# A change to a kernel

A Trainium2 kernel in raw Bass. Each change is traced through the code before it is run; then its result is given, and at the end why.

## The inputs

From the reference program:

~~~python
kernel_name = 'mk_audio_tower_d1_tok_audfeat256_r4_e2b839'
~~~

The reference program's inputs, by name, type and shape:

~~~text
x: float32 [64, 1, 10240]
L0_tok_conv0_w: float32 [128, 1, 10]
L0_tok_conv0_b: float32 [128]
L0_tok_conv1_w: float32 [128, 128, 8]
L0_tok_conv1_b: float32 [128]
L0_tok_conv2_w: float32 [128, 128, 4]
L0_tok_conv2_b: float32 [128]
L0_tok_conv3_w: float32 [128, 128, 4]
L0_tok_conv3_b: float32 [128]
L0_tok_n0_w: float32 [128]
L0_tok_n0_b: float32 [128]
L0_tok_n1_w: float32 [128]
L0_tok_n1_b: float32 [128]
L0_tok_n2_w: float32 [128]
L0_tok_n2_b: float32 [128]
L0_tok_n3_w: float32 [128]
L0_tok_n3_b: float32 [128]
L0_tok_n4_w: float32 [128]
L0_tok_n4_b: float32 [128]
L0_tok_mlp_w1: float32 [128, 512]
L0_tok_mlp_b1: float32 [512]
L0_tok_mlp_w2: float32 [512, 512]
L0_tok_mlp_b2: float32 [512]
L0_tok_mlp_w3: float32 [512, 1]
L0_tok_mlp_b3: float32 [1]
L0_attn_Wq: float32 [64, 64]
L0_attn_bq: float32 [64]
L0_attn_Wk: float32 [64, 64]
L0_attn_bk: float32 [64]
L0_attn_Wv: float32 [64, 64]
L0_attn_bv: float32 [64]
L0_ffn_route_id: int32 [64]
L0_ffn_Wi: float32 [128, 64]
L0_ffn_bi: float32 [128]
L0_ffn_Wr: float32 [2, 16, 128, 128]
L0_ffn_br: float32 [2, 16, 128]
L0_ffn_Ws: float32 [2, 1, 128, 128]
L0_ffn_bs: float32 [2, 1, 128]
L0_ffn_Wo: float32 [64, 128]
L0_ffn_bo: float32 [64]
~~~

## The kernel

This version passes the check below. Parts that the changes do not touch are left out, as marked.

~~~python
import math
from contextlib import ExitStack
import concourse.bass as bass
from concourse import mybir
F32 = mybir.dt.float32
F32R = mybir.dt.float32r
BF16 = mybir.dt.bfloat16
I32 = mybir.dt.int32
ALU = mybir.AluOpType
ACT = mybir.ActivationFunctionType
AX = mybir.AxisListType
P = 128
B = 64
# ... lines 14 to 19 left out
GS = 4
NG = B // GS
# ... lines 22 to 26 left out
NTAP = K0 + 1
# ... lines 28 to 33 left out
BW = STR0 * (BLK - 1) + K0
# ... lines 35 to 39 left out
DM = 512
KC = DM // P
# ... lines 42 to 45 left out
D = 64
# ... lines 47 to 50 left out
W = 2
SLOTS = 4
ROW1, ROW2, ROW3 = 0, 4, 6
NTILE = 7
def conv_tiles(g):
    return ([(1, s) for s in range(4)] if g < NG else []) + ([(3, 0)] if 0 <= g - 2 < NG else []) + \
        ([(2, 0), (2, 1)] if 0 <= g - 1 < NG else [])
def norm_tiles(g):
    return ([(2, 0), (2, 1)] if 0 <= g - 2 < NG else []) + \
        ([(1, s) for s in range(4)] if 0 <= g - 1 < NG else []) + ([(3, 0)] if 0 <= g - 3 < NG else [])
VROWS = 32
# ... lines 62 to 64 left out
LAST = NG + 2
FULL = conv_tiles(LOOP_FROM)
FULLN = norm_tiles(LOOP_FROM)
def before(g, tiles, full_from):
# ... lines 69 to 71 left out
def convs_before(g):
    return before(g, conv_tiles, 2)
def norms_before(g):
    return before(g, norm_tiles, 3)
# ... lines 76 to 91 left out
def has(g, what):
    if not isinstance(g, int):
        return True
    return {"conv1": g < NG, "conv2": 0 <= g - 1 < NG, "conv3": 0 <= g - 2 < NG, "next": g + 1 < NG,
            "batch": 0 <= g - 1 and g <= LAST}[what]
def tiles_of(g, tiles, full):
# ... lines 98 to 104 stand in the diff
BOTH_SECOND = (("A0", [P, 2, 2, 4, T1 + 2], F32R), ("Y1", [P, 2, GS, T1], F32), ("Fp0", [P, 2, DM], F32R),
               ("sq1", [P, 4, T1], F32))
CONV_SECOND = (("A1", [P, 2, 2, GS, T2 + 2], F32R), ("A2", [P, 2, 2, GS, T3 + 2], F32R), ("N", [P, NRING, T1], F32),
               ("AF", [P, NRING, T1], F32), ("Y23", [P, 2, 3, T1], F32), ("sq23", [P, 4, T1], F32))
# ... lines 109 to 111 left out
SET_ROWS = (("S", [P, SR, 2, CH], F32R), ("ps", [P, 3, CH], F32))
PROLOGUE = (("S0", [P, SR0, 2, CH], F32R), ("Gs", [NTAP, NTAP], F32), ("shifts", [NTAP, SHIFT + BW + 1], F32),
            ("last", [NTAP, BW + 1], F32), ("c0", [P, NTAP], F32), ("c0c", [P, NTAP], F32),
            ("onesC", [P, P], F32), ("w0", [RROWS, 2, P], F32), ("w0k", [RROWS, 4], F32), ("w0m", [RROWS, 2], F32),
# ... lines 116 to 123 stand in the diff
TAIL_EARLY_SECOND = (("wx", [P, 2, NE, EW], F32), ("wsh", [P, 2, EW], F32), ("wattn", [P, 3, P], F32),
                     ("bv", [P, 2, P], F32), ("bo", [P, D], F32), ("wi", [P, P], F32), ("wo", [P, D], F32),
                     ("LG", [B, T3], F32), ("csT", [P, B, 2], F32), ("WM", [P, SLOTS, GS, D], F32),
                     ("FT", [P, W, GS, P], F32), ("st", [P, SLOTS, 3, GS, 6], F32), ("mv", [P, SLOTS, 3, GS, 2], F32),
                     ("sd", [P, SLOTS, 3, 2, GS], F32), ("Xn", [P, SLOTS, 2, P], F32), ("H0", [P, SLOTS, GS, D], F32),
# ... lines 129 to 135 stand in the diff
    sb = {}
    def lay(at, table):
        for name, shape, dt in table:
            sb[name] = at.enter_context(nc.sbuf_tensor(name, shape, dt))
    def skip(at, name, size):
        at.enter_context(nc.sbuf_tensor(name, [P, size // 4], F32))
    with ExitStack() as at:
        lay(at, FRONT)
        skip(at, "gap3", FIRST_FREE * GS * T3 * 4 - row_bytes(FRONT))
        lay(at, SETS)
    lay(base, BASE)
    with ExitStack() as at:
        lay(at, SET_ROWS)
    with ExitStack() as at:
        for table in (BOTH_FIRST, CONV_FIRST):
# ... lines 151 to 158 left out
    with ExitStack() as at:
        lay(at, TAIL_LATE_FIRST)
        skip(at, "gap0", row_bytes(BOTH_FIRST) - row_bytes(TAIL_LATE_FIRST))
# ... lines 162 to 167 left out
def pull(steps, n):
    for _ in range(n):
        next(steps, None)
def audio_kernel(nc, a, out):
    with ExitStack() as ctx:
        sb = buffers(nc, ctx)
        bank = [ctx.enter_context(nc.psum_tensor(f"bank{i}", [P, 512], F32)) for i in range(8)]
# ... lines 175 to 178 left out
        block = ctx.enter_context(nc.Block())
# ... lines 180 to 190 left out
        def _(act):
            tail_steps = tail.scalar(act)
# ... lines 193 to 199 left out
        def _(dve):
            tail_steps = tail.vector(dve)
# ... lines 202 to 208 left out
        def _(pe):
            tail_steps = tail.tensor(pe)
# ... lines 211 to 221 left out
class Signals:
    def __init__(self, nc, ctx):
        def sem(name):
            return ctx.enter_context(nc.semaphore(name))
# ... lines 226 to 291 left out
        self.z_gelu = sem("z_gelu")
# ... lines 293 to 328 left out
        self.experts_in = [sem(f"experts_in{h}") for h in range(SLOTS)]
# ... lines 330 to 332 left out
        self.stored = [sem(f"stored{h}") for h in range(SLOTS)]
def convolutions(nc, a, sb, s, bank):
    F, cols, ident, bc, W1, wc1, R, wc23 = sb["F"], sb["cols"], sb["ident"], sb["bc"], sb["W1"], sb["wc1"], sb["R"], sb["wc23"]
# ... lines 336 to 338 left out
    ps, S, wraw, wmean, w0, w0k, w0m, w0t, w0p = sb["ps"], sb["S"], sb["wraw"], sb["wmean"], sb["w0"], sb["w0k"], sb["w0m"], sb["w0t"], sb["w0p"]
    part0, S0, xd, rd = sb["part0"], sb["S0"], sb["xd"], sb["rd"]
    x_in, c0_in, w_in, const_in, ones_set = s.x_in, s.c0_in, s.w_in, s.const_in, s.ones_set
    ident_in, shifts_set, tg_done, tg_ready, shifts, last = s.ident_in, s.shifts_set, s.tg_done, s.tg_ready, sb["shifts"], sb["last"]
# ... lines 343 to 351 left out
    W2, z_gelu = second_weights(R), s.z_gelu
# ... lines 353 to 358 left out
        at = square_of(tile, par)
# ... lines 360 to 376 left out
    def sync(sp):
# ... lines 378 to 411 left out
        for clip in range(RSLOTS):
            for first, end, src in ((0, 2 * NTAP, 0), (2 * NTAP, TAPROWS, 0)):
                rows = scratch[src:src + end - first, clip * T0:(clip + 1) * T0]
                sp.dma_start(R[first:end, clip, :].bitcast(F32), rows).then_inc(s.r_first[clip], 16)
# ... lines 416 to 441 left out
    def gpsimd(pool):
# ... lines 443 to 448 left out
        def load(clip):
# ... lines 450 to 452 left out
            if clip >= RSLOTS:
                pool.wait_ge(conv0_done, 4 * (clip - RSLOTS) + 4)
# ... lines 455 to 457 left out
        def borders0(clip, slot):
# ... lines 459 to 461 left out
            waits_behind(pool, x_in, 16, (h0_low, clip * 4 + 4), (conv1_done, clip - 1))
# ... lines 463 to 478 left out
        def step(g, par):
# ... lines 480 to 487 left out
            if has(g, "conv1") and not has(g, "next"):
                pool.wait_ge(mlp_in, 32)
                pool.wait_ge(conv0_done, B * 4)
# ... lines 491 to 499 left out
    def scalar(act, ahead_steps):
        act.dma_start(ident[:, :], a["ident"]).then_inc(ident_in, 16)
        act.dma_start(cols[:, :], a["cols"]).then_inc(const_in, 16)
# ... lines 503 to 520 left out
        def root_half(h):
            act.wait_ge(s.inv_half, h + 1)
            q = slice(h * CH // 8, (h + 1) * CH // 8)
            ins = nc.scalar.activation(rd[:, :].rearrange("p (r q) -> p r q", r=4)[:, :, q],
                                       var0[:, :].rearrange("p (q r) -> p r q", r=4)[:, :, q], ACT.Sqrt)
            if h:
                ins.then_inc(rstd_ready, 1)
# ... lines 528 to 538 left out
        def relu0(clip, slot, r):
            act.wait_ge(conv0_done, clip * 4 + (r + 1))
            until(act, conv1_done, clip - 1)
            nc.scalar.activation(A0[:, slot, 0, r, 1:T1 + 1], P0[r][:, :], ACT.Relu).then_inc(h0_high, 1)
# ... lines 543 to 553 left out
        def relu(g, par, n, tile):
# ... lines 555 to 569 left out
            nc.scalar.activation(dst, src, ACT.Relu, scale=cols[:, CG + level - 1:CG + level],
                                 bias=cols[:, CN + level - 1:CN + level]).then_inc(relu_done, 1)
# ... lines 572 to 630 left out
    def vector(dve, ahead_steps):
        count = [0]
        def chain(ins):
            count[0] += 1
            ins.then_inc(wsetup, 1)
# ... lines 636 to 645 left out
        nc.vector.tensor_copy(shifts[0:K0, SHIFT:SHIFT + K0], ident[0:K0, 0:K0]).then_inc(shifts_set, 1)
        nc.vector.tensor_copy(last[:, BW:BW + 1], ident[0:NTAP, K0:K0 + 1]).then_inc(shifts_set, 1)
# ... lines 648 to 686 left out
        def inverse(group, parts=(slice(0, CH),)):
            dve.wait_ge(var_ready, (group + 1) * NSTEP)
            chain(nc.vector.tensor_scalar(rstd0[:, :], var0[:, :], 1.0 / (P - 1), EPS, ALU.mult, ALU.add))
            for part in parts:
                ins = nc.vector.reciprocal(var0[:, part], rstd0[:, part])
                if part == parts[-1]:
                    ins.then_inc(inv_ready, 1)
# ... lines 694 to 726 left out
        nc.vector.tensor_tensor(bc[:, :], cols[:, CB:CB + 3], bank[4][:, 16:19], ALU.subtract).then_inc(psetup, 1)
# ... lines 728 to 741 left out
        def low0(clip, slot, r):
            dve.wait_ge(h0_high, clip * 4 + (r + 1))
# ... lines 744 to 845 left out
        def w1_part(part):
            dve.wait_ge(mlp_in, 32)
            if part == 0:
                nc.vector.tensor_copy(sb["W1"][:, 0], raw1).then_inc(s.w1_split, 1)
            else:
                dve.wait_ge(s.w1_split, 1)
                nc.vector.tensor_tensor(sb["W1"][:, 1], raw1, sb["W1"][:, 0].bitcast(F32), ALU.subtract).then_inc(s.w1_split, 1)
        def w2_low_part(k):
            dve.wait_ge(conv0_done, B * 4)
# ... lines 855 to 858 left out
    def tensor(pe, ahead_steps):
# ... lines 860 to 869 left out
        for t in range(BLK):
            o = SHIFT - STR0 * t
            mm = nc.tensor.matmul(bank[6][0:BW + 1, t * NTAP:(t + 1) * NTAP], shifts[:, o:o + BW + 1], Gs[:, :],
                                  start=False, stop=(t == BLK - 1))
        mm.then_inc(tg_done, 1)
        def turn(j):
# ... lines 876 to 880 left out
            for t in range(SBLK):
                mm = nc.tensor.transpose(dst[0:BW, t * P:(t + 1) * P],
                                         xs[:, o + t * BLK * STR0:o + t * BLK * STR0 + BW], ident[:, :])
            mm.then_inc(turned, 1)
        def quad(j):
# ... lines 886 to 890 left out
            for t in range(SBLK):
                c = slice(t * BLK * NTAP, (t + 1) * BLK * NTAP)
                mm = nc.tensor.matmul(quad_bank(j)[:, c], XT0[0:BW + 1, j % 2, t * P:(t + 1) * P],
                                      TG[0:BW + 1, :, :].rearrange("j t k -> j (t k)"), start=True, stop=True)
            mm.then_inc(quad_done, 1)
# ... lines 896 to 903 left out
        def conv0(clip, r, slot):
            at = clip * 4 + r
            if r == 0:
                if clip < RSLOTS:
                    pe.wait_ge(s.r_first[clip], 32)
                else:
                    pe.wait_ge(r_in[slot], 32 * (clip // RSLOTS))
# ... lines 911 to 913 left out
        def conv1(g, s, fill):
            clip = g * 4 + s
# ... lines 916 to 919 left out
            for m, r in INNER_TAPS + BORDER_TAPS:
                tap = 4 * m + (r + 2) % 4
                o = m + (1 if r < 2 else 0)
                if n < 12:
                    pe.wait_ge(h0_low, clip * 4 + r + 1)
                elif n == 12:
                    pe.wait_ge(h0_pads, clip * 4 + 4)
                for w, x in PASSES:
                    mm = nc.tensor.matmul(conv_bank(g, s)[:, :], wc1[:, w, tap, :], A0[:, s % 2, x, r, o:o + T1],
                                          start=(n == 0), stop=(n == 23))
                    n += 1
                    if n == 24:
                        mm.then_inc(conv1_done, 1)
                    elif n in fill:
                        fill[n]()
        def conv_small(g, level, s, fill, done):
# ... lines 936 to 945 left out
            for m, psi in ((0, 0), (1, 1), (0, 1), (1, 0)):
# ... lines 947 to 950 left out
                for wp, x in PASSES:
                    mm = nc.tensor.matmul(dst[:, :], wc23[:, wp, first + tap, :], buf[:, x, psi, cl, o:o + w],
# ... lines 953 to 956 left out
            mm.then_inc(conv2_done if level == 2 else conv3_done, 1)
# ... lines 958 to 963 left out
        def variances(g, par):
# ... lines 965 to 968 left out
            for tile in sorted(tiles, key=lambda t: lane_of(t)[1]):
                group, turn = lane_of(tile)
                last = tile == max((t for t in tiles if lane_of(t)[0] == group), key=lambda t: lane_of(t)[1])
                mm = nc.tensor.matmul(V[group * VROWS:(group + 1) * VROWS, :], selV[:, turn, :],
                                      squares_of(par, tile), start=group not in begun, stop=last)
                begun.add(group)
            mm.then_inc(var_done, 1)
# ... lines 976 to 978 left out
        def step(g, par):
# ... lines 980 to 1002 left out
            if g >= NG:
                pull(ahead_steps, 0 if g == NG else 2)
            if g >= NG:
                variances(g - 1, 1 - par)
                pull(ahead_steps, 17 if g == NG else 16)
# ... lines 1008 to 1019 left out
            elif conv1_on:
                pull(ahead_steps, 3)
                conv3(g, {})
                conv2(g, 0, {})
                pull(ahead_steps, 1)
                conv2(g, 1, {})
            elif g == NG:
                pull(ahead_steps, 4)
                conv3(g, {})
                pull(ahead_steps, 1)
                conv2(g, 0, {})
                conv2(g, 1, {})
            elif g == NG + 1:
                pull(ahead_steps, 4)
# ... lines 1034 to 1037 left out
PASSES = ((0, 0), (0, 1), (1, 0))
def mlp_order(i):
    return [t for t in MLP_ORDER if t[0] == 2 or i + 1 < NG]
def mlp_before(i):
    return i * 8 + KC
# ... lines 1043 to 1051 stand in the diff
        self.rows = slice(i * B // 2, (i + 1) * B // 2)
        self.groups = (i + 1) * NG // 2
        self.steps, self.turned, self.ready = (
            ctx.enter_context(nc.semaphore(f"{name}{i}")) for name in ("imp_steps", "cs_turned", "csT_ready"))
def importance_add(nc, dve, half, sb, s):
    r = half.rows
    nc.vector.memset(sb["ones"][r, :], 1.0).then_inc(half.steps, 1)
    nc.vector.memset(sb["cs"][r, 0:1], 0.0).then_inc(half.steps, 1)
    dve.wait_ge(s.logits_in, 16 * half.groups)
    nc.vector.tensor_copy(sb["impn"][r, :], sb["LG"][r, :]).then_inc(half.steps, 1)
def importance_sigmoid(nc, act, half, sb):
    act.wait_ge(half.steps, 3)
    nc.scalar.activation(sb["imp"][half.rows, :], sb["impn"][half.rows, :], ACT.Sigmoid, bias=sb["b3"][half.rows, :])\
        .then_inc(half.steps, 1)
def importance_cumulate(nc, dve, half, sb):
    imp, impn, isum, ones, cs = sb["imp"], sb["impn"], sb["isum"], sb["ones"], sb["cs"]
    r = half.rows
    dve.wait_ge(half.steps, 4)
    nc.vector.tensor_scalar(impn[r, :], imp[r, :], TEMP, None, ALU.add).then_inc(half.steps, 1)
    dve.wait_ge(half.steps, 5)
    nc.vector.tensor_reduce(isum[r, 0:1], impn[r, :], AX.X, ALU.add).then_inc(half.steps, 1)
    dve.wait_ge(half.steps, 6)
    nc.vector.reciprocal(isum[r, 1:2], isum[r, 0:1]).then_inc(half.steps, 1)
    dve.wait_ge(half.steps, 7)
    nc.vector.tensor_scalar(imp[r, :], impn[r, :], isum[r, 1:2], float(D), ALU.mult, ALU.mult).then_inc(half.steps, 1)
    dve.wait_ge(half.steps, 8)
    nc.vector.tensor_tensor_scan(cs[r, 1:T3 + 1], ones[r, :], imp[r, :], 0.0, ALU.mult, ALU.add).then_inc(half.steps, 1)
def importance_turn(nc, pe, half, sb, banks):
    r = half.rows
    pe.wait_ge(half.steps, 9)
    for k in range(2):
        nc.tensor.transpose(banks[k][:, 0:B // 2], sb["cs"][r, 1 - k:1 - k + T3], sb["ident"][r, r]).then_inc(half.turned, 1)
def importance_out(nc, act, half, sb, banks):
    act.wait_ge(half.turned, 2)
    for k in range(2):
        nc.scalar.activation(sb["csT"][:, half.rows, k], banks[k][:, 0:B // 2], ACT.Copy).then_inc(half.ready, 1)
def pooling_weights(nc, pool, sb, steps, before, wm_ready, q):
    E1, E3 = sb["cs_less_n"], sb["steps_between"]
    c = sb["csT"][:, q * GS:(q + 1) * GS, :].rearrange("p b s -> p (b s)")
    shape = [P, 2 * GS, D + 1]
    nc.gpsimd.tensor_tensor(E1[:, :, :], c.unsqueeze(2).broadcast_to(shape),
                            sb["iota"][:, :].unsqueeze(1).broadcast_to(shape), ALU.subtract).then_inc(steps, 1)
    pool.wait_ge(steps, before + 1)
    nc.gpsimd.tensor_scalar(E1[:, :, :], E1[:, :, :], FAR, 0.0, ALU.min, ALU.max).then_inc(steps, 1)
    pool.wait_ge(steps, before + 2)
    nc.gpsimd.tensor_tensor(E3[:, :, :, :].rearrange("p b s n -> p (b s) n"), E1[:, :, 0:D], E1[:, :, 1:D + 1],
# ... lines 1098 to 1107 stand in the diff
    mlp_setup, f_high, f_low, z_sums, z_gelu, z_high = s.mlp_setup, s.f_high, s.f_low, s.z_sums, s.z_gelu, s.z_high
    z_low, logit_sums, logit_rows, imp_in, wm_ready = s.z_low, s.logit_sums, s.logit_rows, s.imp_in, s.wm_ready
    tail_loaded, tail_summed, conv0_done, conv1_done = s.tail_loaded, s.tail_summed, s.conv0_done, s.conv1_done
    var_done, n_done, relu_done, y_done = s.var_done, s.n_done, s.relu_done, s.y_done
    raw1, raw2 = raw_weights(raw)
    W2 = second_weights(R)
    Lrow = raw[0:LROWS, 0:DM]
    one, weighed = sb["one"], s.weighed
    half = s.halves[0]
    def features(par):
        return sb["Fp0"] if par == 0 else sb["wc1"][:, 0].rearrange("p (w k) n -> p w (k n)", w=2)
    def first_layer(i, k):
        return sb["sq1"][:, 0 if i == 0 else k, :]
    def first_parts(par, part, k):
        at = (part * KC + k) * DM
        return A0[:, par].rearrange("p w r t -> p (w r t)")[:, at:at + DM]
# ... lines 1124 to 1127 left out
    def sync(sp):
# ... lines 1129 to 1134 left out
        for dst, name in ((b3[:, :], "b3"), (iota[:, :], "iota")):
            sp.dma_start(dst, a[name]).then_inc(imp_in, 16)
        for dst, name in ((wx[:, :, :, :], "wr"), (wsh[:, :, :], "ws"), (wattn[:, :, :], "attn"),
                          (bv[:, 0, :], "bv"), (bv[:, 1, :], "bv"), (bo[:, :], "bo"),
                          (wi[:, :], "wi"), (wo[:, :], "wo"), (route[:, :], "route")):
            sp.dma_start(dst, a[name]).then_inc(tail_loaded, 16)
        for e in range(NG // SUMS):
            logit_rows_out(e)
    def gpsimd(pool):
        pool.wait_ge(tail_loaded, 16 * TAIL_LOADS)
        mats = wsh[:, :, 0:P]
        nc.gpsimd.tensor_tensor(mats, mats, ident[:, :].unsqueeze(1).broadcast_to([P, 2, P]), ALU.add)\
# ... lines 1147 to 1157 left out
    def scalar(act, tail_steps):
        def gelu(n, layer, k, i):
            act.wait_ge(z_sums, n + 1)
            if layer == 1:
                if i == 0:
                    act.wait_ge(var_done, NG - 1)
                    until(act, z_low, k)
                elif i == 1:
                    act.wait_ge(var_done, NG)
                    act.wait_ge(z_low, KC)
                else:
                    act.wait_ge(z_low, (i - 1) * KC + (k + 1))
                dst, b = first_layer(i, k), CM1 + k
            else:
                if i < 2:
                    act.wait_ge(n_done, norms_before(NG + i))
                else:
                    act.wait_ge(weighed, (i - 2) * KC + k + 1)
                dst, b = second_layer(i % 2, k), CM2 + k
            nc.scalar.activation(dst, bank[z_bank(n)][:, :], ACT.Gelu, bias=cols[:, b:b + 1]).then_inc(z_gelu, 1)
# ... lines 1178 to 1200 left out
    def vector(dve, tail_steps):
        def split_f(i):
            if i == 1:
                dve.wait_ge(conv1_done, B)
            dve.wait_ge(relu_done, norms_before(i + LOOP_FROM + 1))
            part = features(i % 2)
            nc.vector.tensor_copy(part[:, 0, :], F[:, i * DM:(i + 1) * DM]).then_inc(f_high, 1)
# ... lines 1208 to 1210 left out
        def split_z(n, i, k):
            dve.wait_ge(z_gelu, n + 1)
            if i < 2:
                dve.wait_ge(conv1_done, B - 1 + i)
            hi, lo = (first_parts(i % 2, part, k) for part in range(2))
            nc.vector.tensor_copy(hi, first_layer(i, k)).then_inc(z_high, 1)
            dve.wait_ge(z_high, i * KC + (k + 1))
            nc.vector.tensor_tensor(lo, first_layer(i, k), hi.bitcast(F32), ALU.subtract).then_inc(z_low, 1)
        def weigh(i, k):
            dve.wait_ge(z_gelu, mlp_before(i) + mlp_order(i).index((2, k)) + 1)
# ... lines 1221 to 1224 left out
            else:
                dve.wait_ge(weighed, i * KC + k)
# ... lines 1227 to 1229 left out
        nc.vector.tensor_copy(part[:, 0, :], F[:, 0:DM]).then_inc(f_high, 1)
        yield
        dve.wait_ge(f_high, 1)
        nc.vector.tensor_tensor(part[:, 1, :], F[:, 0:DM], part[:, 0, :].bitcast(F32), ALU.subtract).then_inc(f_low, 1)
# ... lines 1234 to 1257 left out
    def tensor(pe, tail_steps):
        def piece(n, layer, k, i, kc):
# ... lines 1260 to 1263 left out
            depth = 1 if layer == 1 else KC
            for at, (w, x) in enumerate(PASSES):
                if layer == 1:
                    lhs, rhs = W1[:, w, k * P:(k + 1) * P], features(i % 2)[:, x, :]
                else:
                    lhs, rhs = W2[:, w, kc, k * P:(k + 1) * P], first_parts(i % 2, x, kc)
                mm = nc.tensor.matmul(bank[z_bank(n)][:, :], lhs, rhs, start=(kc == 0 and at == 0),
                                      stop=(kc == depth - 1 and at == 2))
            if kc == depth - 1:
                mm.then_inc(z_sums, 1)
        def logits(e):
            pe.wait_ge(weighed, (e + 1) * SUMS * KC)
# ... lines 1276 to 1279 left out
            for r in range(SUMS):
                row = slice(LSTEP * r, LSTEP * r + 1)
                mm = nc.tensor.matmul(bank[LOGIT_BANK][row, :], one[:, :], weighed_sum(r), start=True, stop=True)
            mm.then_inc(logit_sums, 1)
        pe.wait_ge(s.w1_split, 2)
        pe.wait_ge(f_low, 1)
        for k in range(KC):
            piece(k, 1, k, 0, 0)
            yield
        pe.wait_ge(s.w2_low, KC)
        for i in range(NG):
            for j, (layer, k) in enumerate(mlp_order(i)):
                n = mlp_before(i) + j
                if j == 0:
                    pe.wait_ge(z_low, i * KC + KC)
                if (layer, k) == (1, 0):
                    pe.wait_ge(f_low, i + 2)
                depth = 1 if layer == 1 else KC
                for kc in range(depth):
                    piece(n, layer, k, i + 1 if layer == 1 else i, kc)
                    if kc + 1 == depth:
                        if j == 2 and i and i % SUMS == 0:
                            logits(i // SUMS - 1)
                        if (i, j) == (10, 0):
# ... lines 1304 to 1310 stand in the diff
    return bank[6], bank[3]
def expert_banks(bank):
    return bank[2], bank[7]
ROUNDS = NG // W
LAG = {"front": 2, "first": 1, "second": 0, "experts": -1}
def groups(k, part):
    first = (k + LAG[part]) * W
    return [q for q in range(first, first + W) if 0 <= q < NG]
def pool_attend_experts(nc, a, sb, s, bank, out):
    F, cols, ident, HF, PR, H1, mx, prob_sums = sb["F"], sb["cols"], sb["ident"], sb["HF"], sb["PR"], sb["H1"], sb["mx"], sb["prob_sums"]
    XT, QK, Vt, PT, H1b, GW, O, wx, wattn, bv = sb["XT"], sb["QK"], sb["Vt"], sb["PT"], sb["H1b"], sb["GW"], sb["O"], sb["wx"], sb["wattn"], sb["bv"]
    bo, wi, wo, WM, FT, st, mv, sd, Xn, H0 = sb["bo"], sb["wi"], sb["wo"], sb["WM"], sb["FT"], sb["st"], sb["mv"], sb["sd"], sb["Xn"], sb["H0"]
    Xa, route, power = sb["Xa"], sb["route"], sb["power"]
    constants, wm_steps, f_turned, ft_ready, pooled = s.constants, s.wm_steps, s.f_turned, s.ft_ready, s.pooled
    stats, moments, var_eps, invroot, normed, norm_turned = s.stats, s.moments, s.var_eps, s.invroot, s.normed, s.norm_turned
    h0_ready, xt_ready, qkv_done, qk_ready, v_ready = s.h0_ready, s.xt_ready, s.qkv_done, s.qk_ready, s.v_ready
    qk_done, half_scores, half_hidden, scores_done = s.qk_done, s.half_scores, s.half_hidden, s.scores_done
# ... lines 1328 to 1331 left out
    half, S = halves[1], SLOTS
    centred = s.centred
    def front_bank(q):
        return bank[4 + q % W]
    def first_bank(q):
        return first_banks(bank)[q % W]
    def second_bank(q):
        return bank[q % W]
    def expert_bank(q):
        return expert_banks(bank)[q % W]
    rounds = range(-LAG["front"], ROUNDS + 1)
    def sync(sp):
        sp.wait_ge(tail_summed, 1 + 2 * NE // SUMMED)
        sp.wait_ge(s.logit_sums, NG // SUMS)
# ... lines 1346 to 1353 left out
        for q in range(NG):
            sp.wait_ge(o_ready, q + 1)
            sp.dma_start(out[q * GS:(q + 1) * GS].rearrange("b c d -> c b d"), O[:, q % S]).then_inc(stored[q % S], 16)
            if q + S < NG:
                fetch(q + S)
        for h in range(S):
            sp.wait_ge(stored[h], 16 * (NG // S))
    def gpsimd(pool):
        nc.gpsimd.memset(power[:, :], -0.5).then_inc(constants, 1)
        nc.gpsimd.memset(Vt[:, :, :, D:D + 1], 1.0).then_inc(constants, 1)
        def weights(q):
            pool.wait_ge(halves[q * GS // (B // 2)].ready, 2)
# ... lines 1366 to 1377 left out
        for k in rounds:
# ... lines 1379 to 1385 left out
            for q in groups(k, "second"):
                with_bias(q)
            for q in groups(k, "second"):
                inverse_root(2, GS, q)
    def scalar(act):
        def first(q):
            act.wait_ge(norm_turned[0], q + 1)
            until(act, h1_ready, q - S + 1)
            nc.scalar.activation(H0[:, q % S].rearrange("p b n -> p (b n)"), first_bank(q)[:, 0:GS * D], ACT.Relu,
                                 scale=cols[:, CG4:CG4 + 1], bias=cols[:, CN4:CN4 + 1]).then_inc(h0_ready, 1)
# ... lines 1396 to 1400 left out
        def queries_keys(q):
            act.wait_ge(qk_done, q + 1)
            until(act, scores_done, q - S + 1)
            for i, b in ((0, CBQ), (1, CBK)):
                nc.scalar.activation(QK[:, q % S, i].rearrange("p a c -> p (a c)"),
                                     first_bank(q)[:, i * 2 * P:(i + 1) * 2 * P], ACT.Identity,
                                     bias=cols[:, b:b + 1]).then_inc(qk_ready, 1)
        def probs(q):
            act.wait_ge(shift_ready, q + 1)
            until(act, probs_turned, q - S + 1)
            for c in range(GS):
                ins = nc.scalar.activation(PR[:, q % S, c, :], second_bank(q)[:, c * P:(c + 1) * P], ACT.Exp,
                                           scale=D ** -0.5, bias=mx[:, q % S, 1, c:c + 1])
            ins.then_inc(probs_ready, 1)
        def probs_t(q):
            act.wait_ge(probs_turned, q + 1)
            until(act, attended, q - S + 1)
            nc.scalar.activation(PT[:, q % S], second_bank(q)[:, :].rearrange("p (b c) -> p b c", b=GS), ACT.Copy)\
                .then_inc(pt_ready, 1)
        def hidden0(q):
            act.wait_ge(hidden_done[0], q + 1)
            nc.scalar.activation(HF[:, q % S, 0].rearrange("p b c -> p (b c)"), expert_bank(q)[:, :], ACT.Relu,
                                 bias=cols[:, CBI:CBI + 1]).then_inc(hidden_ready[0], 1)
        def hidden(l, q):
            act.wait_ge(hidden_done[1 + l], q + 1)
            for c in range(GS):
                clip = (c % 2) * 2 + c // 2
                ins = nc.scalar.activation(HF[:, q % S, 1 + l, c, :], expert_bank(q)[:, c * P:(c + 1) * P], ACT.Relu,
                                           bias=GW[:, q % S, clip, l, P:EW])
            ins.then_inc(hidden_ready[1 + l], 1)
        for k in rounds:
            for q in groups(k, "experts"):
                turned(1, expert_bank, q)
                yield
            for q in groups(k, "second"):
                probs(q)
                yield
# ... lines 1438 to 1451 stand in the diff
            for q in groups(k, "first"):
                turned(0, first_bank, q)
                yield
            for q in groups(k, "experts"):
# ... lines 1456 to 1462 left out
    def vector(dve):
        def moments_of(norm, n, src, ready, unbias, q):
            dve.wait_ge(ready, q + 1)
            for j in range(n):
                ins = nc.vector.bn_stats(st[:, q % S, norm, j, :], src(j))
            ins.then_inc(stats[norm], 1)
            dve.wait_ge(stats[norm], q + 1)
            for j in range(n):
                ins = nc.vector.bn_aggr(mv[:, q % S, norm, j, :], st[:, q % S, norm, j, :])
            ins.then_inc(moments[norm], 1)
# ... lines 1473 to 1475 left out
        def features(q):
            dve.wait_ge(f_turned, q + 1)
            until(dve, pooled, q - W + 1)
            nc.vector.tensor_copy(FT[:, q % W], front_bank(q)[:, :].rearrange("p (b c) -> p b c", b=GS))\
# ... lines 1480 to 1482 left out
        def norm_pooled(q):
            dve.wait_ge(invroot[0], q + 1)
            until(dve, norm_turned[0], q - S + 1)
            for j in range(2):
                ins = nc.vector.tensor_scalar(Xn[:, q % S, j, :], front_bank(q)[:, j * P:(j + 1) * P],
                                              mv[:, q % S, 0, j, 0:1], sd[:, q % S, 0, 1, j:j + 1], ALU.subtract,
                                              ALU.mult)
            ins.then_inc(normed[0], 1)
# ... lines 1491 to 1499 left out
        def maxima(q):
            dve.wait_ge(scores_done, q + 1)
            nc.vector.tensor_reduce(mx[:, q % S, 0, :], second_bank(q)[:, :].rearrange("p (b c) -> p b c", b=GS), AX.X,
                                    ALU.max).then_inc(max_done, 1)
            dve.wait_ge(max_done, q + 1)
            nc.vector.tensor_scalar(mx[:, q % S, 1, :], mx[:, q % S, 0, :], -D ** -0.5, None, ALU.mult)\
                .then_inc(shift_ready, 1)
        def residual(q):
            dve.wait_ge(attended, q + 1)
            sums = second_bank(q)[:, 0:GS * (D + 1)].rearrange("p (b d) -> p b d", b=GS)
            nc.vector.reciprocal(prob_sums[:, q % S, :], sums[:, :, D]).then_inc(inv_sum, 1)
            dve.wait_ge(inv_sum, q + 1)
            until(dve, h1b_ready, q - S + 1)
            for c in range(GS):
                ins = nc.vector.scalar_tensor_tensor(H1[:, q % S, c, :], sums[:, c, 0:D], prob_sums[:, q % S, c:c + 1],
                                                     H0[:, q % S, c, :], ALU.mult, ALU.add)
            ins.then_inc(h1_ready, 1)
        def less_mean(i, H, q):
            dve.wait_ge(moments[1 + i], q + 1)
            until(dve, norm_turned[1 + i], q - S + 1)
            mean = mv[:, q % S, 1 + i, :, 0:1].broadcast_to([P, GS, D])
            nc.vector.tensor_tensor(Xa[:, q % S, i], H[:, q % S], mean, ALU.subtract).then_inc(centred[i], 1)
        def layer_norm(i, q):
            dve.wait_ge(invroot[1 + i], q + 1)
            dve.wait_ge(centred[i], q + 1)
            scale = sd[:, q % S, 1 + i, 1, :].unsqueeze(2).broadcast_to([P, GS, D])
            nc.vector.tensor_tensor(Xa[:, q % S, i], Xa[:, q % S, i], scale, ALU.mult).then_inc(normed[1 + i], 1)
        def moments_second(q):
            moments_of(2, GS, lambda j: H1[:, q % S, j, :], h1_ready, 1.0, q)
        def outputs(q):
# ... lines 1530 to 1532 left out
            nc.vector.tensor_tensor(O[:, q % S].rearrange("p b d -> p (b d)"), expert_bank(q)[:, 0:GS * D],
                                    H1b[:, q % S].rearrange("p b d -> p (b d)"), ALU.add).then_inc(o_ready, 1)
        for k in rounds:
            for q in groups(k, "second"):
                maxima(q)
                yield
# ... lines 1539 to 1546 stand in the diff
                yield
            for q in groups(k, "front"):
                moments_pooled(q)
                yield
            for q in groups(k, "first"):
# ... lines 1552 to 1558 stand in the diff
            for q in groups(k, "second"):
# ... lines 1560 to 1565 stand in the diff
            for q in groups(k, "experts"):
                outputs(q)
                yield
            for q in groups(k, "second"):
# ... lines 1570 to 1574 left out
    def tensor(pe):
        def turn_features(q):
            until(pe, normed[0], q - W + 1)
            for c in range(GS):
                clip = q * GS + c
                mm = nc.tensor.transpose(front_bank(q)[:, c * P:(c + 1) * P], F[:, clip * T3:(clip + 1) * T3], ident[:, :])
            mm.then_inc(f_turned, 1)
        def pool_time(q):
            pe.wait_ge(ft_ready, q + 1)
            pe.wait_ge(wm_ready, q + 1)
            for c in range(GS):
                pair, one = divmod(c, 2)
                mm = nc.tensor.matmul(front_bank(q)[one * D:(one + 1) * D, pair * P:(pair + 1) * P],
                                      WM[:, q % S, c, :], FT[:, q % W, c, :], start=True, stop=True)
            mm.then_inc(pooled, 1)
        def turn_pooled(q):
            pe.wait_ge(normed[0], q + 1)
            until(pe, v_ready, q - W + 1)
            for j in range(2):
                mm = nc.tensor.transpose(first_bank(q)[:, j * P:(j + 1) * P], Xn[:, q % S, j, :], ident[:, :])
            mm.then_inc(norm_turned[0], 1)
        def turn_normed(i, dst, q):
            pe.wait_ge(normed[1 + i], q + 1)
            if i == 1:
                pe.wait_ge(half.ready, 2)
                until(pe, o_ready, q - W + 1)
            for j in range(2):
                src = Xa[:, q % S, i, 2 * j:2 * j + 2, :].rearrange("p b d -> p (b d)")
                mm = nc.tensor.transpose(dst(q)[:, j * P:(j + 1) * P], src, ident[:, :])
            mm.then_inc(norm_turned[1 + i], 1)
        def queries_keys(q):
            pe.wait_ge(xt_ready[0], q + 1)
            x = XT[:, q % S, 0].rearrange("p a c -> p (a c)")
            for i in range(2):
                mm = nc.tensor.matmul(first_bank(q)[:, i * 2 * P:(i + 1) * 2 * P], wattn[:, i, :], x, start=True,
                                      stop=True)
            mm.then_inc(qk_done, 1)
        def values(q):
            pe.wait_ge(qk_ready, 2 * q + 2)
            for j in range(2):
                mm = nc.tensor.matmul(first_bank(q)[:, j * P:(j + 1) * P], XT[:, q % S, 0, j, :], wattn[:, 2, :],
                                      start=True, stop=True)
            mm.then_inc(qkv_done, 1)
# ... lines 1618 to 1624 stand in the diff
                pe.wait_ge(half_scores, q + 1)
            r = slice(one * D, (one + 1) * D)
            for pair in range(2):
                c = 2 * pair + one
                mm = nc.tensor.matmul(second_bank(q)[:, c * P:(c + 1) * P], QK[r, q % S, 0, pair, :],
                                      QK[r, q % S, 1, pair, :], start=True, stop=True)
            mm.then_inc((half_scores, scores_done)[turn], 1)
        def turn_probs(q):
            pe.wait_ge(probs_ready, q + 1)
            for c in range(GS):
                mm = nc.tensor.transpose(second_bank(q)[:, c * P:(c + 1) * P], PR[:, q % S, c, :], ident[:, :])
            mm.then_inc(probs_turned, 1)
        def attend(q):
            pe.wait_ge(pt_ready, q + 1)
            pe.wait_ge(v_ready, q + 1)
            for c in range(GS):
                mm = nc.tensor.matmul(second_bank(q)[:, c * (D + 1):(c + 1) * (D + 1)], PT[:, q % S, c, :],
                                      Vt[:, q % S, c, :], start=True, stop=True)
            mm.then_inc(attended, 1)
        def hidden0(turn, q):
            one = (turn + q) % 2
            if turn == 0:
                pe.wait_ge(xt_ready[1], q + 1)
            else:
                pe.wait_ge(half_hidden, q + 1)
            r = slice(one * D, (one + 1) * D)
            nc.tensor.matmul(expert_bank(q)[:, one * 2 * P:(one + 1) * 2 * P], wi[r, :],
                             XT[r, q % S, 1].rearrange("p a c -> p (a c)"), start=True, stop=True)\
                .then_inc((half_hidden, hidden_done[0])[turn], 1)
        def hidden(l, q):
            pe.wait_ge(hidden_ready[l], q + 1)
            if l == 0:
                pe.wait_ge(experts_in[q % S], 16 * GS * (q // S + 1))
            for c in range(GS):
                clip = (c % 2) * 2 + c // 2
                mm = nc.tensor.matmul(expert_bank(q)[:, c * P:(c + 1) * P], GW[:, q % S, clip, l, 0:P],
                                      HF[:, q % S, l, c, :], start=True, stop=True)
            mm.then_inc(hidden_done[1 + l], 1)
        def outputs(q):
            pe.wait_ge(hidden_ready[2], q + 1)
            for c in range(GS):
                clip = (c % 2) * 2 + c // 2
                mm = nc.tensor.matmul(expert_bank(q)[:, clip * D:(clip + 1) * D], HF[:, q % S, 2, c, :], wo[:, :],
                                      start=True, stop=True)
            mm.then_inc(out_done, 1)
        pe.wait_ge(tail_loaded, 16 * TAIL_LOADS)
        for k in rounds:
            for q in groups(k, "second"):
                scores(0, q)
                yield
            for q in groups(k, "second"):
                scores(1, q)
                yield
            for q in groups(k, "experts"):
                turn_normed(1, expert_bank, q)
# ... lines 1680 to 1686 left out
            for q in groups(k, "experts"):
                hidden0(0, q)
                yield
            for q in groups(k, "experts"):
                hidden0(1, q)
                yield
            for q in groups(k, "second"):
# ... lines 1694 to 1698 left out
            for q in groups(k, "experts"):
                hidden(0, q)
                yield
            for q in groups(k, "second"):
# ... lines 1703 to 1707 left out
            for q in groups(k, "experts"):
# ... lines 1709 to 1713 left out
            for q in groups(k, "experts"):
# ... lines 1715 to 1732 left out
    at = convs_before(g) + n
    return 2 + at % 2 if at < FIRST_WIDE else (5, 6, 3)[(at - FIRST_WIDE) % 3]
def left_before(g, n):
    at = convs_before(g) + n
# ... lines 1737 to 1823 left out
~~~

## The check

Each version is built for the chip and then run in the instruction-level simulator with its race detector on. The run must end, and the outputs must be finite and agree with the reference within bounds. A version can fail by a data race, a semaphore race, a deadlock, NaN or inf, wrong values, a read of memory that it has not written, or a refusal by the build. The simulator fills memory that was never written with NaN and refuses most reads of bytes that still belong to an earlier tile.

## Change 1, to the kernel above

~~~diff
--- before.py
+++ after.py
@@ -98,7 +98,7 @@
     return tiles(g) if isinstance(g, int) else full
 BASE = (("F", [P, B * T3], F32), ("cols", [P, NCOLS], F32), ("ident", [P, P], F32),
         ("bc", [P, 3], F32), ("one", [P, 1], F32))
-BOTH_FIRST = (("W1", [P, 2, DM], F32R), ("raw", [P, (KC + 1) * DM], F32), ("wc1", [P, 2, 8, P], F32R),
+BOTH_FIRST = (("wc1", [P, 2, 8, P], F32R), ("W1", [P, 2, DM], F32R), ("raw", [P, (KC + 1) * DM], F32),
               ("R", [P, RSLOTS, T0], F32R))
 CONV_FIRST = (("wc23", [P, 2, 8, P], F32R), ("W0", [P, P], F32R), ("selV", [P, 2, VROWS], F32),
               ("vs", [P, T1], F32), ("iv", [P, T1], F32), ("rs", [P, T1], F32), ("RB", [P, NWIDE, T1], F32))
@@ -116,8 +116,7 @@
             ("w0t", [RROWS, 2, P], F32), ("w0p", [RROWS, P], F32R), ("part0", [RROWS, 3], F32))
 TAPS = (("wraw", [P, 16, P], F32), ("wmean", [P, 16], F32))
 FIRST_FREE = NSETS * SET * 3 // 4 // GS - LOOP_FROM
-TAIL_LATE_FIRST = (("HF", [P, SLOTS, 3, GS, P], F32), ("PR", [P, SLOTS, GS, P], F32), ("H1", [P, SLOTS, GS, D], F32),
-                   ("mx", [P, SLOTS, 2, GS], F32), ("prob_sums", [P, SLOTS, GS], F32))
+TAIL_LATE_FIRST = (("PR", [P, SLOTS, GS, P], F32), ("HF", [P, SLOTS, 3, GS, P], F32), ("H1", [P, SLOTS, GS, D], F32))
 TAIL_EARLY_FIRST = (("XT", [P, SLOTS, 2, 2, P], F32), ("QK", [P, SLOTS, 2, 2, P], F32), ("Vt", [P, SLOTS, GS, D + 1], F32))
 TAIL_LATE_SECOND = (("PT", [P, SLOTS, GS, P], F32), ("H1b", [P, SLOTS, GS, D], F32), ("GW", [P, SLOTS, GS, 2, EW], F32),
                     ("O", [P, SLOTS, GS, D], F32))
@@ -129,7 +128,7 @@
                      ("Xa", [P, SLOTS, 2, GS, D], F32), ("imp", [B, T3], F32), ("impn", [B, T3], F32),
                      ("ones", [B, T3], F32), ("steps_between", [P, GS, 2, D], F32), ("cs_less_n", [P, 2 * GS, D + 1], F32),
                      ("cs", [B, T3 + 1], F32), ("isum", [B, 2], F32), ("iota", [P, D + 1], F32), ("route", [1, B], I32),
-                     ("b3", [B, 1], F32), ("power", [P, GS], F32))
+                     ("b3", [B, 1], F32), ("power", [P, GS], F32), ("mx", [P, SLOTS, 2, GS], F32), ("prob_sums", [P, SLOTS, GS], F32))
 def row_bytes(table):
     return sum(math.prod(shape[1:]) * (2 if dt == BF16 else 4) for _, shape, dt in table)
 def buffers(nc, base):
@@ -1043,9 +1042,13 @@
 LOGIT_BANK = 2
 SUMS = 4
 def z_bank(n):
-    return (0, 1, 7)[n % 3]
+    return (0, 1, 7)[n % 3] if n < mlp_before(NG - 1) else (7, 2)[n % 2]
 def bank_free(n):
-    return max(n - 2, 0)
+    last = mlp_before(NG - 1)
+    if n < last:
+        return max(n - 2, 0)
+    before = [m for m in range(n) if z_bank(m) == z_bank(n)]
+    return before[-1] + 1 if before else last
 MLP_CHUNKS = mlp_before(NG - 1) + KC
 class Half:
     def __init__(self, nc, ctx, i):
@@ -1098,10 +1101,11 @@
                             ALU.subtract).then_inc(steps, 1)
     pool.wait_ge(steps, before + 3)
     nc.gpsimd.tensor_tensor(sb["WM"][:, q % SLOTS], E3[:, :, 0, :], E3[:, :, 1, :], ALU.subtract).then_inc(wm_ready, 1)
-PRIMED = {"tensor": {(11, 1): 2, (11, 5): 2, (12, 3): 2, (12, 4): 2, (13, 0): 2, (13, 4): 2, (14, 1): 2, (14, 5): 2},
+PRIMED = {"tensor": {(11, 1): 2, (11, 5): 2, (12, 3): 2, (12, 4): 2, (13, 0): 2, (13, 4): 2, (14, 1): 2, (14, 5): 2,
+                     (15, 0): 4, (15, 1): 2, (15, 2): 2, (15, 3): 2},
           "vector": {(11, 3): 2, (11, 7): 2, (12, 1): 2, (12, 4): 2, (12, 7): 2, (13, 1): 2, (13, 3): 2, (13, 4): 2,
-                     (14, 7): 2},
-          "scalar": {(12, 5): 2, (13, 5): 2, (14, 3): 2}}
+                     (14, 7): 2, (15, 1): 2, (15, 2): 4},
+          "scalar": {(12, 5): 2, (13, 5): 2, (14, 3): 2, (15, 1): 2, (15, 2): 2, (15, 3): 2}}
 def importance_mlp(nc, a, sb, s, bank):
     F, cols, ident, W1, raw, R, A0, Y1, LG, b3 = sb["F"], sb["cols"], sb["ident"], sb["W1"], sb["raw"], sb["R"], sb["A0"], sb["Y1"], sb["LG"], sb["b3"]
     iota, wx, wsh, wattn, bv, bo, wi, wo, route = sb["iota"], sb["wx"], sb["wsh"], sb["wattn"], sb["bv"], sb["bo"], sb["wi"], sb["wo"], sb["route"]
@@ -1304,7 +1308,7 @@
                             importance_turn(nc, pe, half, sb, first_banks(bank))
                         pull(tail_steps, PRIMED["tensor"].get((i, j), 0))
                     yield
-        pull(tail_steps, 2 * W)
+        pull(tail_steps, 2)
         logits(NG // SUMS - 1)
     return Engines(sync, gpsimd, scalar, vector, tensor)
 def first_banks(bank):
@@ -1438,14 +1442,14 @@
             for q in groups(k, "first"):
                 first(q)
                 yield
+            for q in groups(k, "experts"):
+                hidden0(q)
+                yield
+            for q in groups(k, "second"):
+                probs_t(q)
+                yield
             if k == 0:
                 importance_sigmoid(nc, act, half, sb)
-            for q in groups(k, "experts"):
-                hidden0(q)
-                yield
-            for q in groups(k, "second"):
-                probs_t(q)
-                yield
             for q in groups(k, "experts"):
                 hidden(0, q)
                 yield
@@ -1539,8 +1543,6 @@
             for q in groups(k, "front"):
                 features(q)
                 yield
-            if k == 0:
-                importance_add(nc, dve, half, sb, s)
             for q in groups(k, "first"):
                 moments_first(q)
                 less_mean(0, H0, q)
@@ -1552,7 +1554,7 @@
                 layer_norm(0, q)
                 yield
             if k == 0:
-                importance_cumulate(nc, dve, half, sb)
+                importance_add(nc, dve, half, sb, s)
             for q in groups(k, "second"):
                 residual(q)
                 yield
@@ -1560,6 +1562,8 @@
                 moments_second(q)
                 less_mean(1, H1, q)
                 yield
+            if k == 0:
+                importance_cumulate(nc, dve, half, sb)
             for q in groups(k, "front"):
                 norm_pooled(q)
                 yield
@@ -1618,7 +1622,7 @@
         def scores(turn, q):
             one = (turn + q) % 2
             if turn == 0:
-                pe.wait_ge(s.z_gelu, MLP_CHUNKS)
+                pe.wait_ge(s.z_gelu, mlp_before(NG - 1))
                 pe.wait_ge(qk_ready, 2 * q + 2)
                 until(pe, h1_ready, q - W + 1)
             else:
~~~

### Trace

1. Hunks in order.
- BOTH_FIRST: `wc1` moves ahead of `W1`, `raw`; `R` stays last.
- TAIL_LATE_FIRST becomes PR, HF, H1; `mx` and `prob_sums` move to the end of TAIL_EARLY_SECOND.
- `z_bank`: from n = mlp_before(15) = 124, banks 7 and 2. `bank_free` follows.
- PRIMED: pulls in i = 15 for tensor, vector and scalar.
- Tensor tail pull: 4 becomes 2.
- Scalar: `importance_sigmoid` goes after `probs_t`.
- Vector: `importance_add` goes after `layer_norm(0)`, `importance_cumulate` after `moments_second`.
- `scores`: wait on `z_gelu` drops from 128 to 124.

2. First region bytes. wc1 = 2·8·128·4 = 8192 at [0,8192). W1 = 4096 at [8192,12288). raw = 10240 at [12288,22528). R starts at 22528, as before. PR = 4·4·128·4 = 8192, exactly over wc1. HF = 24576 at [8192,32768). H1 starts at 32768; before it was 24576 + 8192 = 32768, so H1 has not moved.

3. Does early PR destroy live data? `features(1)` lives in `wc1[:, 0]`, 4096 bytes, and PR slots 0 and 1 cover exactly that. Its last readers are the layer-1 pieces of group 15, issued in i = 14, all with n < 124. `probs(0)` waits `shift_ready`, behind `scores_done`, behind `pe.wait_ge(s.z_gelu, mlp_before(NG - 1))`. A count of 124 means gelus 0 to 123 have completed, so those matmuls are over. The conv1 reads of wc1 ended earlier: `split_f(1)` already waits `conv1_done, B`.

4. Could HF overwrite `Lrow` (raw, [12288,14336)) or W2 in R? The first `hidden0` is for experts at k = 1. Its XT comes from `turn_normed(1, ...)`, which waits `half.ready, 2` for half 1. That stands on `logits_in` at 16·16 = 256, so every logit row has been copied and moved, and layer 2 has ended. Ordered.

5. H1 covers part of R, where W2 lives, and `scores` no longer implies that the MLP is finished. Who writes H1 first? `residual(0)` on vector. Vector pulls total 9·2 = 18 before the new ones: k = -2 uses 6 (features, moments_pooled, norm_pooled) and k = -1 uses 12. The new pulls are 2 + 4: maxima(0,1), features(4,5), moments_first(2,3). Residual lies outside them, behind vector's own `weigh(15,3)`, whose wait is `z_gelu` 128. W2 has no reader left by then. `mx`, written in the new window, would have lain in R; its move takes it off that address.

6. PT is written early by `probs_t(0,1)`. TAIL_LATE_SECOND's placement is left out; if it starts with A0, slots 0 and 1 take bytes [0,4096). Group 15's z parts are `A0[:, 1]`, starting at 2·4·514·4 = 16448. Group 14's parts in `A0[:, 0]` are finished at 124. H1b slots 0 and 1 at [8192,10240) are also below 16448. GW is fetched by sync only after `logit_sums, NG // SUMS`.

7. Banks. n = 124: bank 7, previous user 122, bank_free 123. n = 125: bank 2, no earlier MLP user, 124. n = 126: 125. n = 127: 126. Banks 0 and 1 last hold n = 123 and 121, so 124 frees both for `second_bank`. Logits(3) writes bank 2 behind `weighed` 64, which requires gelu 127. The reader of logits(2) in bank 2 is in left-out lines. Gelus of i = 14 wait `weighed` up to 52, issued after PE's (12,2) logits; the copy itself is not visible. Expert use of banks 2 and 7 waits for half 1.

8. PE pulls. The 16 old ones finish k = -2 (4) and k = -1 (12). At (15,0): scores(0) and scores(1) for q = 0, 1. The next three pairs and the final pair are partly hidden; the line counts and the vector schedule fit turn_features and turn_pooled, then turn_probs, then pool_time. pool_time(4,5) needs `ft_ready` from features at vector (15,2) and weights of half 0. Neither waits for logits(3).

9. Is there a circle in i = 15? Scalar: gelu 125, probs(0,1) waiting vector maxima, which wait PE scores at (15,0). Then gelu 126 and first(2,3), waiting turn_pooled at the latest by PE (15,2). Then gelu 127 and probs_t, waiting turn_probs at PE (15,3). PE piece 127 needs z_gelu 126, which gelu 125 supplies before probs blocks. Vector's moments_first(2) needs first(2), issued after gelu 126. Each chain runs backwards in issue order.

10. Importance order. Scalar pulls: 6 old use up k = -1; the 6 new end on the yield after `probs_t(1)`, so `importance_sigmoid` is traced only after the MLP. Vector's add, waiting 256, is likewise outside the 24 pulls. Step counts on `half.steps` remain 2 + 1, 1, then 5: thresholds 3, 4 to 9 hold. Cumulate now follows residual, which waits `attended`. Would PE's `importance_turn` precede attend? Its call is left out; the gaps of 7, 5 and 5 lines are filled by loops of three lines, which puts it after attend. Scalar's `importance_out` similarly fits the tail of its round, after queries_keys. No circle results on this reading.

11. Overlay. `SET_ROWS` (S, ps) is laid at the first region's start too. wc1 used to begin at 14336 and now begins at 0. Would S still be live when wc1 is filled? S + ps = 4·CH·(2·SR + 3) bytes; SR, CH and wc1's writer are all left out. Nothing printed shows a collision, and nothing closes the question. It is the largest residual risk, as a race or wrong weights.

12. Space. mx and prob_sums add 128 + 64 = 192 bytes to the second tail table; gap0 grows by the same 192. The total cannot be formed. New operands keep their shapes, dtypes and engines.

13. Weighing. The count of yields, the bank split, the unmoved H1 and the PR/wc1 match agree on every visible path. The riskiest visible access is PR over `wc1[:, 0]`, closed by the `z_gelu` 124 wait in `scores`. The unseen placement against S and ps keeps doubt. The forecast is a pass; a race would be the likeliest alternative.

Verdict before the run: it passes the check (chance of passing: 66 in 100).

### Result

The version read memory that it had not written, or went out of bounds.

~~~text
RuntimeError: Attempt to read data for sbuf tensor wc1 (id: 23) accessed memory that's potentially conflicting with
  - S (line 138, 
~~~

## Trying a fix

Step 11 named this overlay: the message, cut after "line 138,", sets `wc1` (id 23) against `S`, because `BOTH_FIRST` now lays `wc1` at byte 0. The repair returns `wc1` to 14336. `PR` can stay first, because its slots 0 and 1 then exactly cover `W1`, dead at `z_gelu` 124.

~~~diff
--- before.py
+++ after.py
@@ -99,5 +99,5 @@
 BASE = (("F", [P, B * T3], F32), ("cols", [P, NCOLS], F32), ("ident", [P, P], F32),
         ("bc", [P, 3], F32), ("one", [P, 1], F32))
-BOTH_FIRST = (("wc1", [P, 2, 8, P], F32R), ("W1", [P, 2, DM], F32R), ("raw", [P, (KC + 1) * DM], F32),
+BOTH_FIRST = (("W1", [P, 2, DM], F32R), ("raw", [P, (KC + 1) * DM], F32), ("wc1", [P, 2, 8, P], F32R),
               ("R", [P, RSLOTS, T0], F32R))
 CONV_FIRST = (("wc23", [P, 2, 8, P], F32R), ("W0", [P, P], F32R), ("selV", [P, 2, VROWS], F32),
~~~

`wc1` regains its passing address, and sizes do not change. `PR` slots 2 and 3 now cover `Lrow` at 4096, but `probs(2)` follows `maxima(2)`, issued on vector after `importance_add` has waited for `logits_in` 256. `W1` serves no piece from 124 on. The remaining risk is a fault hidden so far: the reader of bank 2 before piece 125, the left-out yields, or early `PT` over `A0`. A pass is likelier. Chance of passing: 80 in 100.

The patched version passed the check.

The pass confirms `wc1` at byte 14336 and `PR` over `W1`, though it was not run on a chip. The patch cures the fault by moving the early tenant off the start of `S`. How far `S` reaches, and which lines write `S` and `wc1`, is left out, so that 14336 is a safe place for `wc1` rests on the passing runs and not on printed lines. It adds no wait and gives up only the `PR` over `wc1` match. The moved importance calls, the bank split and the new pulls stay, none of them tested alone.

## Why change 1 failed

The rule comes from the check's text: most reads of bytes that still belong to an earlier tile are refused. Before the change the first 14336 bytes of the region held `W1` and `raw`. In the printed lines `W1` is written only by `w1_part`, behind `dve.wait_ge(mlp_in, 32)`, so a late tenant stood over the start of `S`. `conv1` needs `wc1` from the first clips, likely while `S` was still in use.

On a chip (not run) the bytes are physically shared, so a late `S` write would likely give wrong weights.

The trace in hindsight. Step 11 found the place, then dropped it: "Nothing printed shows a collision, and nothing closes the question." The overlap in space was already certain, as the step's own first sentences imply: `SET_ROWS` and `BOTH_FIRST` are laid from one base, so `S` and `wc1` share byte 0 whatever `SR` and `CH` are. Only the lifetimes remained open, and the lines that would settle them are left out.

The printed wait in `w1_part` and the early reads in `conv1` pointed one way on those. Step 11 assumed that an unclosed overlay could be weighed as a pass. Step 13 let the PR/`wc1` match outweigh it, although `z_gelu` 124 guards only the end of `wc1`'s life and says nothing of its start.

That match was not needed either: in the patched version the same count frees `W1`, whose 4096 bytes are those of `PR` slots 0 and 1. The byte counts of step 2 and the end of life in step 3 hold.

To carry over. When a change reorders buffers in a table laid over freed buffers, compare the first write of each moved buffer with the last use of what lay there before, as well as its last read with the next tenant. An early-needed buffer moved to where only late ones stood is a warning.
